# A change to a kernel

A Trainium2 kernel in Tile for eight cores. Each change is traced through the code before it is run; then its result is given, and at the end why.

## The inputs

From the reference program:

~~~python
kernel_name = 'mk_adj_preln_d1_adj_r2_b8da49'
_drawn_inputs = setup_float32
def setup_float32(seed: int=0):
    np.random.seed(seed)
    _w = jnp.asarray
    def _rec_inputs():
        import jax
        import jax.numpy as jnp
        _gk = jax.random.key(0)
        x = 7.22e-05 + 1 * jax.random.normal(jax.random.fold_in(_gk, 1), (32, 256, 1024), jnp.float32)
        _w = (1.0 + jnp.arange(256, dtype=jnp.float32)) ** (-0.5)
        _w = _w / _w.mean()
        _pij = jnp.clip(0.0078125 * _w[:, None] * _w[None, :], 0.0, 1.0)
        _a = jax.random.uniform(jax.random.fold_in(_gk, 2), (256, 256)) < _pij
        _a = jnp.logical_or(_a, jnp.swapaxes(_a, -1, -2))
        _a = jnp.logical_or(_a, jnp.eye(256, dtype=bool))
        _af = _a.astype(jnp.float32)
        _af = _af * jax.random.uniform(jax.random.fold_in(_gk, 3), (256, 256), jnp.float32, 0.05, 0.0885215)
        adj = _af
        return (x, adj)
    x, adj = _rec_inputs()
    def _L0_gnn_setup():
        import jax, jax.numpy as jnp
        import numpy as np
        B, S, N = (8, 256, 1024)
        HID = 256
        K = 8
        def _construct_adj(x, k):
            Bn, Sn, Nn = x.shape
            fv = x.mean(axis=1)
            nf = fv / jnp.linalg.norm(fv, axis=1, keepdims=True)
            sim = nf[:, :, None] * nf[:, None, :]
            kk = min(k, Nn - 1)
            _, idx = jax.lax.top_k(sim, kk + 1)
            idx = idx[..., 1:]
            b_ix = jnp.arange(Bn)[:, None, None]
            r_ix = jnp.arange(Nn)[None, :, None]
            adj = jnp.zeros((Bn, Nn, Nn), x.dtype).at[b_ix, r_ix, idx].set(1.0)
            adj = jnp.maximum(adj, jnp.swapaxes(adj, 1, 2))
            d = jnp.arange(Nn)
            adj = adj.at[:, d, d].set(1.0)
            return adj
        def _gc(x, adj, W, b):
            deg = adj.sum(axis=2, keepdims=True)
            deg = jnp.where(deg == 0, jnp.ones_like(deg), deg)
            h = x @ W.T + b
            return jnp.einsum('bij,bjh->bih', adj / deg, h)
        key = jax.random.key(0)
        k0, k1, k2 = jax.random.split(key, 3)
        x = jax.random.normal(k0, (B, S, N), jnp.float32)
        W1 = jax.random.normal(k1, (HID, S), jnp.float32) * 0.02
        b1 = jnp.zeros((HID,), jnp.float32)
        W2 = jax.random.normal(k2, (S, HID), jnp.float32) * 0.02
        b2 = jnp.zeros((S,), jnp.float32)
        return {'x': x, 'W1': W1, 'b1': b1, 'W2': W2, 'b2': b2}
    _L0_gnn_all = _L0_gnn_setup()
    _L0_gnn_in = {k: v for k, v in _L0_gnn_all.items() if k in ('b1', 'b2')}
    del _L0_gnn_all
    return {'x': x, 'adj': adj, 'L0_gnn_b1': _L0_gnn_in['b1'], 'L0_gnn_b2': _L0_gnn_in['b2']}
def setup_float32(seed=0):
    import zlib
    import numpy as np
    out = dict(_drawn_inputs(seed))
    spreads = {'L0_gnn_b1': (0.0, 0.555), 'L0_gnn_b2': (0.0, 0.1)}
    factors = {}
    for name, (base, spread) in spreads.items():
        noise = np.random.default_rng([zlib.crc32(name.encode()), seed]).standard_normal(out[name].shape)
        drawn = base * np.exp(spread * noise) if base else spread * noise
        out[name] = jnp.asarray(drawn.astype(out[name].dtype))
    for name, factor in factors.items():
        out[name] = (out[name] * factor).astype(out[name].dtype)
    return out
def setup_inputs():
    return {k: jnp.asarray(v).astype(jnp.bfloat16) for k, v in setup_float32(0).items()}
~~~

## The kernel

This version passes the check below.

~~~python
from concourse import mybir
from concourse.masks import make_identity
from concourse.replica_groups import (
    CoreAddress,
    get_dma_mask_from_physical,
    logical_to_physical_core_id,
)
ACT = mybir.ActivationFunctionType
OP = mybir.AluOpType
BF = mybir.dt.bfloat16
F32 = mybir.dt.float32
NB = 4
EPS = 1e-5
BIG = 1.0e30
LOWEST = -3.0e38
N_WARM = 7
SUB = 96
SETS = ([1, 1, 1, 1, 1, 2, 2, 3, 2, 2], [1, 2, 3, 2, 3, 2, 1], [3, 5, 4, 2], [3, 5, 4, 2])
OWN = (5, 1, 1, 1)
def input_shard_spec():
    return {"x": (("core_a", "core_b", "hbm"), None, None)}
def kernel(tc, ins, outs):
    nc = tc.nc
    x, adj, b1, b2 = ins["x"], ins["adj"], ins["L0_gnn_b1"], ins["L0_gnn_b2"]
    out = outs[0]
    v, s, g, t = nc.vector, nc.scalar, nc.gpsimd, nc.tensor
    with (
        tc.sbuf_pool(name="const", bufs=1) as cp,
        tc.sbuf_pool(name="big", bufs=1) as bp,
        tc.sbuf_pool(name="work", bufs=2) as wp,
        tc.psum_pool(name="pp", bufs=4) as pp,
        tc.psum_pool(name="pq", bufs=2) as pq,
        tc.psum_pool(name="sm", bufs=1) as sm,
    ):
        xs = [bp.tile([128, 2, 1024], BF, name=f"x{b}") for b in range(NB)]
        os_ = [bp.tile([128, 2, 2, 512], BF, name=f"o{b}") for b in range(NB)]
        recv = [bp.tile([128, 7, 2, 2, 512], BF, name=f"rv{b}") for b in range(NB)]
        w = cp.tile([128, 2, 256], BF, name="w")
        bb = cp.tile([128, 2, 2], BF, name="bb")
        ident = cp.tile([128, 128], BF, name="ident")
        delta = cp.tile([128, 8], F32, name="delta")
        eps81 = cp.tile([128, 1], F32, name="eps81")
        par = cp.tile([128, 4], BF, name="par")
        half = cp.tile([128, 128], F32, name="half")
        sel = cp.tile([128, 4, 128], BF, name="sel")
        tiny = cp.tile([128, 1], F32, name="tiny")
        zeros = cp.tile([128, 512], BF, name="zeros")
        bias = cp.tile([128, 2, 2], F32, name="bias")
        wt = cp.tile([128, 2, 256], BF, name="wt")
        ws = cp.tile([128, 2, 256], BF, name="ws")
        rz = [cp.tile([128, 2, 4, 32], BF, name=f"rz{i}") for i in range(2)]
        tri = [cp.tile([128, 9 if b else 15], F32, name=f"tri{b}") for b in range(NB)]
        junk = cp.tile([128, 512], BF, name="junk")
        mt2 = [cp.tile([128, 8, 2], BF, name=f"mt{i}") for i in range(2)]
        with (
            tc.manual_schedule(),
            tc.collective(
                replica_groups=[list(range(8))], shared_outs=[rv[:] for rv in recv], sems=sum(map(len, SETS))
            ) as cc,
        ):
            for st, h in ((0, 0), (1, 0), (0, 1), (1, 1)):
                nc.sync.dma_start(
                    out=xs[0][:, st, h * 512 : (h + 1) * 512],
                    in_=x[0, st * 128 : (st + 1) * 128, h * 512 : (h + 1) * 512],
                )
            nc.sync.dma_start(out=w[:], in_=adj.rearrange("(a p) n -> p a n", p=128))
            for b in range(1, NB):
                nc.sync.dma_start(out=xs[b][:], in_=x[b].rearrange("(a p) n -> p a n", p=128))
                if b == 1:
                    nc.sync.dma_start(out=bb[:, 0, :], in_=b1.rearrange("(a p) -> p a", p=128))
                    nc.sync.dma_start(out=bb[:, 1, :], in_=b2.rearrange("(a p) -> p a", p=128))
            v.memset(eps81[:], 81.0 * EPS)
            s.activation(out=tiny[:], in_=eps81[:], func=ACT.Sqrt)
            v.memset(zeros[:], 0.0)
            for i in range(2):
                v.memset(rz[i][:], 0.0)
                v.memset(mt2[i][:], 1.0)
            for b in range(NB):
                k = 6 if b else 12
                v.memset(tri[b][:, k : k + 1], 512.0 if b else 512.0 - SUB)
            v.memset(half[:], 0.5)
            make_identity(nc, ident[:])
            quad = ident[:].rearrange("p (i m) -> p i m", i=4)[:, :, 0:4]
            v.tensor_copy(out=delta[:].rearrange("p (h j) -> p h j", h=2), in_=quad[:, 0:4:2, :])
            with nc.allow_low_precision(reason="zeros and ones"):
                v.tensor_reduce(
                    out=par[:], in_=quad.rearrange("p i j -> p j i"), axis=mybir.AxisListType.X, op=OP.max
                )
            v.tensor_scalar(
                out=sel[:], in0=par[:].unsqueeze(2).to_broadcast([128, 4, 128]),
                scalar1=-BIG, scalar2=None, op0=OP.mult,
            )
            def warm(n):
                for _ in range(n):
                    wm = pq.tile([128, 512], F32, name="wm", tag="pq")
                    t.matmul(wm[:], zeros[:, 0:128], zeros[:], start=True, stop=True)
            warm(N_WARM)
            wtp = sm.tile([128, 2, 256], BF, name="wtp", tag="misc")
            class Batch:
                pass
            def begin(b):
                o = Batch()
                o.b, o.x, o.o = b, xs[b], os_[b]
                o.rz, o.mt, o.tri = rz[b % 2], mt2[b % 2], tri[b]
                o.st6 = wp.tile([128, 2, 6], F32, name="st6")
                o.nm = wp.tile([128, 1], F32, name="nm")
                o.mv = wp.tile([128, 2, 2], F32, name="mv")
                o.sd = wp.tile([128, 2], F32, name="sd")
                o.r = wp.tile([128, 2], F32, name="r")
                o.u = wp.tile([128, 2, 1024], BF, name="u")
                o.wr = wp.tile([128, 2, 256], BF, name="wr")
                return o
            def bn(o, st, h):
                dst = o.tri[:, 0:6] if st else o.st6[:, h, :]
                v.bn_stats(out=dst, in_=o.x[:, st, h * 512 : (h + 1) * 512])
            def mean_act(o):
                lo, k = (0, 7) if o.b else (SUB, 13)
                s.activation(
                    out=junk[:, lo:], in_=o.x[:, 1, lo:512], func=ACT.Identity, scale=1.0 / (512 - lo),
                    accum_out=o.tri[:, k : k + 1],
                )
                s.activation(out=o.nm[:], in_=o.tri[:, k : k + 1], func=ACT.Copy, scale=-1.0)
            def m2_act(o):
                lo, k = (0, 8) if o.b else (SUB, 14)
                s.activation(
                    out=junk[:, lo:], in_=o.x[:, 1, lo:512], func=ACT.Square, bias=o.nm[:],
                    accum_out=o.tri[:, k : k + 1],
                )
            def aggr(o, st):
                v.bn_aggr(out=o.mv[:, st, :], in_=o.tri[:] if st else o.st6[:])
            def mk_sd(o):
                s.activation(out=o.sd[:], in_=o.mv[:, :, 1], func=ACT.Sqrt, bias=eps81[:], scale=81.0)
            def mk_rz(o):
                with nc.allow_low_precision(reason="bf16 matmul operand"):
                    v.reciprocal(
                        out=o.rz[:].rearrange("p a j m -> p a (j m)")[:, :, 0:128:33],
                        in_=o.sd[:].unsqueeze(2).to_broadcast([128, 2, 4]),
                    )
            def mk_wr(o):
                v.reciprocal(out=o.r[:], in_=o.sd[:])
                for st in range(2):
                    s.activation(
                        out=o.wr[:, st, :], in_=wt[:, st, :], func=ACT.Copy, scale=o.r[:, st : st + 1]
                    )
            def mk_u(o, st):
                v.tensor_scalar(
                    out=o.u[:, st, :], in0=o.x[:, st, :], scalar1=o.mv[:, st, 0:1], scalar2=o.mv[:, st, 0:1],
                    op0=OP.max, op1=OP.subtract,
                )
            def mk_f8(o, st):
                for j in range(4):
                    for grp in range(4):
                        q = 4 * (grp // 2) + j
                        t.matmul(
                            o.f8[32 * grp : 32 * grp + 32, :], o.rz[:, st, j, :],
                            o.u[:, st, q * 128 : (q + 1) * 128],
                            start=(st == 0 and j == 0), stop=(st == 1 and j == 3),
                        )
            def mk_p1(o, st, h, kts=(0, 1)):
                for kt in kts:
                    if st == 0:
                        o.p1[kt, h] = pp.tile([128, 512], F32, name="p1", tag="pp")
                    t.matmul(
                        o.p1[kt, h][:], o.wr[:, st, kt * 128 : (kt + 1) * 128],
                        o.u[:, st, h * 512 : (h + 1) * 512],
                        start=(st == 0), stop=False, skip_group_check=True,
                    )
            def mk_ut(o, qq):
                pt = pq.tile([128, 2, 256], BF, name="pt", tag="pq")
                for i in range(2):
                    q = qq * 2 + i
                    for st in range(2):
                        t.transpose(
                            pt[:, i, st * 128 : (st + 1) * 128], o.u[:, st, q * 128 : (q + 1) * 128], ident[:]
                        )
                s.activation(out=o.ut[:, qq * 2 : qq * 2 + 2, :], in_=pt[:], func=ACT.Copy)
            def finish_u(o, prev):
                aggr(o, 1)
                mk_sd(o)
                mk_u(o, 0)
                mk_rz(o)
                mk_u(o, 1)
                if prev:
                    evac_act(prev, 0, 1)
                    evac_act(prev, 1, 1)
                    ship(prev.b)
                else:
                    s.activation(out=wt[:], in_=wtp[:], func=ACT.Copy)
                mk_wr(o)
                f8bank = sm.tile([128, 512], F32, name="f8", tag="f8")
                o.f8 = f8bank[:, 0:128]
                o.ft = f8bank[:, 128:136]
                o.qp = f8bank[:, 256:384]
                o.p1, o.p2 = {}, {}
                mk_f8(o, 0)
                mk_f8(o, 1)
            def add_x(o, so, h):
                pool, tag = (pq, "pq") if h == 0 else (pp, "pp")
                o.p2[so, h] = pool.tile([128, 512], F32, name="p2", tag=tag)
                t.matmul(
                    o.p2[so, h][:], ident[:], o.x[:, so, h * 512 : (h + 1) * 512],
                    start=True, stop=False, skip_group_check=True,
                )
            def topk(o, nxt):
                c16 = wp.tile([128, 16], F32, name="c16")
                f8s = wp.tile([128, 128], F32, name="f8s")
                f8b = wp.tile([128, 128], F32, name="f8b")
                v.max(out=c16[:, 0:8], in_=o.f8)
                v.match_replace(out=f8b[:], in_to_replace=c16[:, 0:8], in_values=o.f8, imm_value=LOWEST)
                s.activation(out=f8s[:], in_=o.f8, func=ACT.Copy)
                v.max(out=c16[:, 8:16], in_=f8b[:])
                dd = wp.tile([128, 8, 10], F32, name="dd")
                v.tensor_tensor(
                    out=dd[:], in0=c16[:, 0:10].unsqueeze(1).to_broadcast([128, 8, 10]),
                    in1=delta[:].unsqueeze(2).to_broadcast([128, 8, 10]), op=OP.mult,
                )
                misc = sm.tile([128, 512], F32, name="misc", tag="misc")
                rr = misc[:, 32:112]
                o.ss = misc[:, 128:132].rearrange("p (a b) -> p a b", a=2)
                o.e1p = misc[:, 160:162]
                o.cps = misc[:, 144:148].rearrange("p (a b) -> p a b", a=2)
                o.ut = wp.tile([128, 8, 256], BF, name="ut")
                mk_ut(o, 0)
                mk_ut(o, 1)
                mk_p1(o, 0, 0)
                mk_p1(o, 0, 1, (0,))
                mk_p1(o, 0, 1, (1,))
                t.matmul(rr, half[:], dd[:].rearrange("p a b -> p (a b)"), start=True, stop=True)
                t.matmul(o.ft, f8s[:], delta[:], start=True, stop=True)
                fts = wp.tile([128, 8], F32, name="fts")
                s.activation(out=fts[:], in_=o.ft, func=ACT.Copy)
                mk_ut(o, 2)
                mk_ut(o, 3)
                mk_p1(o, 1, 0)
                mk_p1(o, 1, 1, (0,))
                if nxt:
                    bn(nxt, 0, 0)
                v16 = wp.tile([128, 16], F32, name="v16")
                rb = wp.tile([128, 80], F32, name="rb")
                hi = wp.tile([128, 1], F32, name="hi")
                af = wp.tile([128, 8], F32, name="af")
                a8 = wp.tile([128, 128], F32, name="a8")
                o.m8 = wp.tile([128, 128], BF, name="m8")
                v.max(out=v16[:, 0:8], in_=rr)
                v.tensor_tensor(out=hi[:], in0=v16[:, 0:1], in1=v16[:, 1:2], op=OP.add)
                v.match_replace(out=rb[:], in_to_replace=v16[:, 0:8], in_values=rr, imm_value=LOWEST)
                v.scalar_tensor_tensor(
                    out=af[:], in0=fts[:], scalar=hi[:], in1=fts[:], op0=OP.is_lt, op1=OP.mult
                )
                v.max(out=v16[:, 8:16], in_=rb[:])
                v.tensor_scalar(
                    out=o.mt[:, :, 0], in0=af[:], scalar1=v16[:, 9:10], scalar2=v16[:, 8:9],
                    op0=OP.subtract, op1=OP.is_gt,
                )
                v.scalar_tensor_tensor(
                    out=a8[:], in0=f8s[:], scalar=hi[:], in1=f8s[:], op0=OP.is_lt, op1=OP.mult
                )
                v.tensor_scalar(
                    out=o.m8[:], in0=a8[:], scalar1=v16[:, 9:10], scalar2=v16[:, 8:9],
                    op0=OP.subtract, op1=OP.is_gt,
                )
                o.mb = wp.tile([128, 4, 128], BF, name="mb")
                g.tensor_tensor(
                    out=o.mb[:], in0=o.m8[:].unsqueeze(1).to_broadcast([128, 4, 128]),
                    in1=par[:].unsqueeze(2).to_broadcast([128, 4, 128]), op=OP.mult,
                )
            def add_rows(o, dst, lhs, rhs, grps, js=(0, 1, 2, 3)):
                for j in js:
                    for grp in grps:
                        h, a = grp // 2, grp % 2
                        rows = slice(32 * grp, 32 * grp + 32)
                        t.matmul(
                            dst[a, h][:, j * 128 : (j + 1) * 128], lhs(rows, j), rhs(rows, j),
                            start=False, stop=True, skip_group_check=True,
                        )
            def masked(o, nxt):
                for st in range(2):
                    for q in range(8):
                        t.matmul(
                            o.cps[:, st, :], o.ut[:, q, st * 128 : (st + 1) * 128], o.mt[:, q, :],
                            start=(q == 0), stop=(q == 7),
                        )
                cb = wp.tile([128, 2, 2], BF, name="cb")
                s.activation(out=cb[:], in_=o.cps, func=ACT.Copy)
                mask_rows = (o, o.p1, lambda r, j: sel[r, j, :], lambda r, j: o.m8[r, :])
                mk_p1(o, 1, 1, (1,))
                add_rows(*mask_rows, (0, 1), js=(0,))
                for kt in range(2):
                    for st in range(2):
                        t.matmul(
                            o.ss[:, kt, :], o.wr[:, st, kt * 128 : (kt + 1) * 128], cb[:, st, :],
                            start=(st == 0), stop=(st == 1),
                        )
                add_rows(*mask_rows, (0, 1), js=(1, 2, 3))
                add_rows(*mask_rows, (2, 3))
                add_x(o, 0, 0)
                if nxt:
                    bn(nxt, 1, 1)
                if o.b == 0:
                    s.activation(out=ws[:], in_=wt[:], func=ACT.Copy, scale=1.0 / 9.0)
            def layer1(o, nxt):
                o.d1 = wp.tile([128, 2], F32, name="d1")
                ht = wp.tile([128, 2], F32, name="ht")
                h8 = wp.tile([128, 2], BF, name="h8")
                wv = wp.tile([128, 2], F32, name="wv")
                o.e1 = wp.tile([128, 2], F32, name="e1")
                v.tensor_tensor(out=o.d1[:], in0=o.ss[:, :, 0], in1=bias[:, 0, :], op=OP.add)
                v.scalar_tensor_tensor(
                    out=ht[:], in0=o.ss[:, :, 1], scalar=9.0 / 1024.0, in1=bias[:, 0, :],
                    op0=OP.mult, op1=OP.add,
                )
                o.h1 = wp.tile([128, 2, 1024], BF, name="h1")
                sums = wp.tile([128, 2, 2], F32, name="sums")
                def relu(h):
                    s.activation(
                        out=o.h1[:, 0, h * 512 : (h + 1) * 512], in_=o.p1[0, h][:], func=ACT.Relu,
                        bias=o.d1[:, 0:1], accum_out=sums[:, 0, h : h + 1],
                    )
                    v.scalar_tensor_tensor(
                        out=o.h1[:, 1, h * 512 : (h + 1) * 512], in0=o.p1[1, h][:], scalar=o.d1[:, 1:2],
                        in1=zeros[:], op0=OP.add, op1=OP.max, accum_out=sums[:, 1, h : h + 1],
                    )
                g.tensor_scalar(out=h8[:], in0=ht[:], scalar1=0.0, scalar2=8.0, op0=OP.max, op1=OP.mult)
                g.tensor_scalar(
                    out=wv[:], in0=ht[:], scalar1=0.0, scalar2=8.0 * (9.0 / 1024.0 - 1.0), op0=OP.max, op1=OP.mult
                )
                relu(0)
                t0 = wp.tile([128, 2], F32, name="t0")
                t1 = wp.tile([128, 2], F32, name="t1")
                g.tensor_scalar(
                    out=t1[:], in0=sums[:, :, 0], scalar1=9.0 / 1024.0, scalar2=None, op0=OP.mult
                )
                g.tensor_tensor(out=t0[:], in0=t1[:], in1=wv[:], op=OP.add)
                relu(1)
                for so in range(2):
                    for kt in range(2):
                        t.matmul(
                            o.e1p[:, so : so + 1], ws[:, kt, so * 128 : (so + 1) * 128], h8[:, kt : kt + 1],
                            start=(kt == 0), stop=(kt == 1),
                        )
                v.tensor_tensor(out=o.e1[:], in0=o.e1p, in1=bias[:, 1, :], op=OP.add)
                v2 = wp.tile([128, 2], BF, name="v2")
                v.scalar_tensor_tensor(
                    out=v2[:], in0=sums[:, :, 1], scalar=9.0 / 1024.0, in1=t0[:], op0=OP.mult, op1=OP.add
                )
                if nxt:
                    bn(nxt, 0, 1)
                    aggr(nxt, 0)
                    mean_act(nxt)
                def mains(so, h, kts=(0, 1)):
                    fresh = (so, h) not in o.p2
                    if fresh:
                        pool, tag = (pq, "pq") if h == 0 else (pp, "pp")
                        o.p2[so, h] = pool.tile([128, 512], F32, name="p2", tag=tag)
                    for kt in kts:
                        t.matmul(
                            o.p2[so, h][:], ws[:, kt, so * 128 : (so + 1) * 128],
                            o.h1[:, kt, h * 512 : (h + 1) * 512],
                            start=fresh and kt == kts[0], stop=False, skip_group_check=True,
                        )
                mains(0, 0)
                mains(1, 0, (0,))
                if o.b == 0:
                    t.matmul(
                        o.p2[1, 0][:, 0:256], ident[:], o.x[:, 1, 0:256],
                        start=False, stop=False, skip_group_check=True,
                    )
                else:
                    add_x(o, 0, 1)
                for kt in range(2):
                    for grp in range(4):
                        a = grp % 2
                        t.matmul(
                            o.qp[32 * grp : 32 * grp + 32, :], v2[:, kt : kt + 1].to_broadcast([128, 32]),
                            ws[:, kt, a * 128 : (a + 1) * 128],
                            start=(kt == 0), stop=(kt == 1),
                        )
                qs = wp.tile([128, 128], BF, name="qs")
                s.activation(out=qs[:], in_=o.qp, func=ACT.Copy)
                if nxt:
                    m2_act(nxt)
                mains(1, 0, (1,))
                if o.b == 0:
                    add_rows(o, o.p2, lambda r, j: qs[r, :], lambda r, j: o.mb[r, j, :], (0,))
                    add_rows(o, o.p2, lambda r, j: qs[r, :], lambda r, j: o.mb[r, j, :], (1,))
                    add_x(o, 0, 1)
                else:
                    add_rows(o, o.p2, lambda r, j: qs[r, :], lambda r, j: o.mb[r, j, :], (0, 1))
                mains(0, 1)
                if o.b < NB - 1:
                    add_x(o, 1, 1)
                mains(1, 1)
                add_rows(o, o.p2, lambda r, j: qs[r, :], lambda r, j: o.mb[r, j, :], (2, 3))
            def evac_act(o, so, h):
                s.activation(
                    out=o.o[:, h, so, :], in_=o.p2[so, h][:], func=ACT.Identity, bias=o.e1[:, so : so + 1]
                )
            def evac_dve(o, so, h):
                v.scalar_tensor_tensor(
                    out=o.o[:, h, so, :], in0=o.p2[so, h][:], scalar=o.e1[:, so : so + 1],
                    in1=o.x[:, so, h * 512 : (h + 1) * 512], op0=OP.add, op1=OP.add,
                )
            def evac_quarters(o):
                for so in range(2):
                    s.activation(
                        out=o.o[:, 0, so, 0:256], in_=o.p2[so, 0][:, 0:256], func=ACT.Identity,
                        bias=o.e1[:, so : so + 1],
                    )
                    if so == 0:
                        v.tensor_scalar(
                            out=o.o[:, 0, so, 256:512], in0=o.p2[so, 0][:, 256:512],
                            scalar1=o.e1[:, so : so + 1], scalar2=None, op0=OP.add,
                        )
                    else:
                        v.scalar_tensor_tensor(
                            out=o.o[:, 0, so, 256:512], in0=o.p2[so, 0][:, 256:512],
                            scalar=o.e1[:, so : so + 1], in1=o.x[:, so, 256:512], op0=OP.add, op1=OP.add,
                        )
            def ship(b):
                for arm in tc.SwitchCoreId([mybir.EngineType.Pool, mybir.EngineType.SP], n=128):
                    me = arm.logical % 8
                    base = arm.logical - me
                    phys = [logical_to_physical_core_id(base + q, arm.node_id_4) for q in range(8)]
                    masks = [get_dma_mask_from_physical(phys[q], phys[0]) for q in range(8)]
                    near = [q for q in range(1, 8) if masks[q].bit_count() == 16]
                    far = [q for q in range(1, 8) if q not in near]
                    line = [(q, h) for h in range(2) for q in near + far]
                    if len(near) == 3:
                        n0, n1, n2 = near
                        f0, f1, f2, f3 = far
                        line = [
                            (n0, 0), (n1, 0), (f0, 0), (f1, 0), (f2, 0), (n0, 1), (n2, 0),
                            (f0, 1), (f1, 1), (f3, 0), (n1, 1), (f2, 1), (n2, 1), (f3, 1),
                        ]
                    whole = slice(0, 2)
                    pieces = [(q, h, whole) for q, h in line]
                    mine = [(0, whole), (1, whole)]
                    if b == 0:
                        parts = [slice(0, 1), slice(1, 2)]
                        pieces = [(q, h, p) for q, h in line[:2] for p in parts] + pieces[2:]
                        mine = [(0, p) for p in parts] + mine[1:]
                    slot = sum(map(len, SETS[:b]))
                    sets, at = [], 0
                    for n in SETS[b]:
                        sets.append(pieces[at : at + n])
                        at += n
                    def put(row, h, p, src):
                        nc.sync.dma_start(
                            out=out[row, p.start * 128 : p.stop * 128, h * 512 : (h + 1) * 512].rearrange(
                                "(a p) n -> p a n", p=128
                            ),
                            in_=src,
                        )
                    if me == 0:
                        if b == 0:
                            cc.wait_entry_barrier(synchronizes=[])
                        for h, p in mine[:-1]:
                            put(b, h, p, os_[b][:, h, p])
                        for k, group in enumerate(sets):
                            if k == OWN[b]:
                                put(b, 1, whole, os_[b][:, 1])
                            cc.wait_inc(
                                cc.sems[slot + k], sum(masks[q].bit_count() for q, h, p in group),
                                acquire=[recv[b][:, q - 1, h, p] for q, h, p in group],
                            )
                            for q, h, p in group:
                                put(q * NB + b, h, p, recv[b][:, q - 1, h, p])
                    else:
                        dst = CoreAddress.from_physical(phys[0])
                        todo = [(k, h, p) for k, group in enumerate(sets) for q, h, p in group if q == me]
                        for k, h, p in todo:
                            cc.remote_dma(
                                recv[b][:, me - 1, h, p], os_[b][:, h, p], remote_sem=cc.sems[slot + k],
                                pid=dst.pnc, routing_id=dst.rid, dma_engine_mask=masks[me],
                            )
            o = begin(0)
            bn(o, 0, 0)
            mean_act(o)
            m2_act(o)
            v.bn_stats(out=o.tri[:, 6:12], in_=o.x[:, 1, 0:SUB])
            bn(o, 0, 1)
            bn(o, 1, 1)
            aggr(o, 0)
            for a in range(2):
                for c in range(2):
                    t.transpose(
                        wtp[:, c, a * 128 : (a + 1) * 128], w[:, a, c * 128 : (c + 1) * 128], ident[:]
                    )
            warm(3)
            prev = None
            for b in range(NB):
                nxt = begin(b + 1) if b + 1 < NB else None
                finish_u(o, prev)
                topk(o, nxt)
                if b == 0:
                    v.tensor_copy(out=bias[:], in_=bb[:])
                masked(o, nxt)
                layer1(o, nxt)
                if b == 0:
                    evac_quarters(o)
                else:
                    evac_act(o, 0, 0)
                    evac_dve(o, 1, 0)
                if not nxt:
                    evac_act(o, 0, 1)
                    evac_dve(o, 1, 1)
                    ship(b)
                prev, o = o, nxt
~~~

## The check

Each version is built for the chip and then run in the instruction-level simulator with its race detector on. The run must end, and the outputs must be finite and agree with the reference within bounds. A version can fail by a data race, a semaphore race, a deadlock, NaN or inf, wrong values, a read of memory that it has not written, or a refusal by the build. The simulator fills memory that was never written with NaN and refuses most reads of bytes that still belong to an earlier tile. Tile gives a tile its slot at its first write; tiles of one tag take their slots in the order in which the code first writes them, while other ready work may be reordered; a deadlock over slots is found when the kernel is built.

## Change 1, to the kernel above

~~~diff
--- before.py
+++ after.py
@@ -225,24 +225,27 @@
                 mk_p1(o, 0, 0)
                 mk_p1(o, 0, 1, (0,))
                 mk_p1(o, 0, 1, (1,))
+                mk_p1(o, 1, 0, (0,))
                 t.matmul(rr, half[:], dd[:].rearrange("p a b -> p (a b)"), start=True, stop=True)
                 t.matmul(o.ft, f8s[:], delta[:], start=True, stop=True)
                 fts = wp.tile([128, 8], F32, name="fts")
                 s.activation(out=fts[:], in_=o.ft, func=ACT.Copy)
                 mk_ut(o, 2)
                 mk_ut(o, 3)
-                mk_p1(o, 1, 0)
-                mk_p1(o, 1, 1, (0,))
+                mk_p1(o, 1, 0, (1,))
+                mk_p1(o, 1, 1)
                 if nxt:
                     bn(nxt, 0, 0)
                 v16 = wp.tile([128, 16], F32, name="v16")
                 rb = wp.tile([128, 80], F32, name="rb")
                 hi = wp.tile([128, 1], F32, name="hi")
                 af = wp.tile([128, 8], F32, name="af")
+                lo = wp.tile([128, 1], F32, name="lo")
                 a8 = wp.tile([128, 128], F32, name="a8")
                 o.m8 = wp.tile([128, 128], BF, name="m8")
                 v.max(out=v16[:, 0:8], in_=rr)
                 v.tensor_tensor(out=hi[:], in0=v16[:, 0:1], in1=v16[:, 1:2], op=OP.add)
+                g.tensor_scalar(out=a8[:], in0=f8s[:], scalar1=hi[:], scalar2=None, op0=OP.is_lt)
                 v.match_replace(out=rb[:], in_to_replace=v16[:, 0:8], in_values=rr, imm_value=LOWEST)
                 v.scalar_tensor_tensor(
                     out=af[:], in0=fts[:], scalar=hi[:], in1=fts[:], op0=OP.is_lt, op1=OP.mult
@@ -252,12 +255,11 @@
                     out=o.mt[:, :, 0], in0=af[:], scalar1=v16[:, 9:10], scalar2=v16[:, 8:9],
                     op0=OP.subtract, op1=OP.is_gt,
                 )
+                v.tensor_tensor(out=lo[:], in0=v16[:, 8:9], in1=v16[:, 9:10], op=OP.add)
+                if o.b == 0:
+                    v.tensor_copy(out=bias[:], in_=bb[:])
                 v.scalar_tensor_tensor(
-                    out=a8[:], in0=f8s[:], scalar=hi[:], in1=f8s[:], op0=OP.is_lt, op1=OP.mult
-                )
-                v.tensor_scalar(
-                    out=o.m8[:], in0=a8[:], scalar1=v16[:, 9:10], scalar2=v16[:, 8:9],
-                    op0=OP.subtract, op1=OP.is_gt,
+                    out=o.m8[:], in0=f8s[:], scalar=lo[:], in1=a8[:], op0=OP.is_gt, op1=OP.mult
                 )
                 o.mb = wp.tile([128, 4, 128], BF, name="mb")
                 g.tensor_tensor(
@@ -283,16 +285,13 @@
                 cb = wp.tile([128, 2, 2], BF, name="cb")
                 s.activation(out=cb[:], in_=o.cps, func=ACT.Copy)
                 mask_rows = (o, o.p1, lambda r, j: sel[r, j, :], lambda r, j: o.m8[r, :])
-                mk_p1(o, 1, 1, (1,))
-                add_rows(*mask_rows, (0, 1), js=(0,))
+                add_rows(*mask_rows, (0, 1, 2, 3))
                 for kt in range(2):
                     for st in range(2):
                         t.matmul(
                             o.ss[:, kt, :], o.wr[:, st, kt * 128 : (kt + 1) * 128], cb[:, st, :],
                             start=(st == 0), stop=(st == 1),
                         )
-                add_rows(*mask_rows, (0, 1), js=(1, 2, 3))
-                add_rows(*mask_rows, (2, 3))
                 add_x(o, 0, 0)
                 if nxt:
                     bn(nxt, 1, 1)
@@ -360,13 +359,7 @@
                         )
                 mains(0, 0)
                 mains(1, 0, (0,))
-                if o.b == 0:
-                    t.matmul(
-                        o.p2[1, 0][:, 0:256], ident[:], o.x[:, 1, 0:256],
-                        start=False, stop=False, skip_group_check=True,
-                    )
-                else:
-                    add_x(o, 0, 1)
+                add_x(o, 0, 1)
                 for kt in range(2):
                     for grp in range(4):
                         a = grp % 2
@@ -380,12 +373,7 @@
                 if nxt:
                     m2_act(nxt)
                 mains(1, 0, (1,))
-                if o.b == 0:
-                    add_rows(o, o.p2, lambda r, j: qs[r, :], lambda r, j: o.mb[r, j, :], (0,))
-                    add_rows(o, o.p2, lambda r, j: qs[r, :], lambda r, j: o.mb[r, j, :], (1,))
-                    add_x(o, 0, 1)
-                else:
-                    add_rows(o, o.p2, lambda r, j: qs[r, :], lambda r, j: o.mb[r, j, :], (0, 1))
+                add_rows(o, o.p2, lambda r, j: qs[r, :], lambda r, j: o.mb[r, j, :], (0, 1))
                 mains(0, 1)
                 if o.b < NB - 1:
                     add_x(o, 1, 1)
@@ -401,21 +389,14 @@
                     in1=o.x[:, so, h * 512 : (h + 1) * 512], op0=OP.add, op1=OP.add,
                 )
             def evac_quarters(o):
-                for so in range(2):
+                for c in (slice(0, 256), slice(256, 512)):
                     s.activation(
-                        out=o.o[:, 0, so, 0:256], in_=o.p2[so, 0][:, 0:256], func=ACT.Identity,
-                        bias=o.e1[:, so : so + 1],
-                    )
-                    if so == 0:
-                        v.tensor_scalar(
-                            out=o.o[:, 0, so, 256:512], in0=o.p2[so, 0][:, 256:512],
-                            scalar1=o.e1[:, so : so + 1], scalar2=None, op0=OP.add,
-                        )
-                    else:
-                        v.scalar_tensor_tensor(
-                            out=o.o[:, 0, so, 256:512], in0=o.p2[so, 0][:, 256:512],
-                            scalar=o.e1[:, so : so + 1], in1=o.x[:, so, 256:512], op0=OP.add, op1=OP.add,
-                        )
+                        out=o.o[:, 0, 0, c], in_=o.p2[0, 0][:, c], func=ACT.Identity, bias=o.e1[:, 0:1]
+                    )
+                    v.scalar_tensor_tensor(
+                        out=o.o[:, 0, 1, c], in0=o.p2[1, 0][:, c], scalar=o.e1[:, 1:2],
+                        in1=o.x[:, 1, c], op0=OP.add, op1=OP.add,
+                    )
             def ship(b):
                 for arm in tc.SwitchCoreId([mybir.EngineType.Pool, mybir.EngineType.SP], n=128):
                     me = arm.logical % 8
@@ -432,11 +413,11 @@
                             (n0, 0), (n1, 0), (f0, 0), (f1, 0), (f2, 0), (n0, 1), (n2, 0),
                             (f0, 1), (f1, 1), (f3, 0), (n1, 1), (f2, 1), (n2, 1), (f3, 1),
                         ]
-                    whole = slice(0, 2)
+                    whole = slice(0, 512)
                     pieces = [(q, h, whole) for q, h in line]
                     mine = [(0, whole), (1, whole)]
                     if b == 0:
-                        parts = [slice(0, 1), slice(1, 2)]
+                        parts = [slice(0, 256), slice(256, 512)]
                         pieces = [(q, h, p) for q, h in line[:2] for p in parts] + pieces[2:]
                         mine = [(0, p) for p in parts] + mine[1:]
                     slot = sum(map(len, SETS[:b]))
@@ -446,7 +427,7 @@
                         at += n
                     def put(row, h, p, src):
                         nc.sync.dma_start(
-                            out=out[row, p.start * 128 : p.stop * 128, h * 512 : (h + 1) * 512].rearrange(
+                            out=out[row, :, h * 512 + p.start : h * 512 + p.stop].rearrange(
                                 "(a p) n -> p a n", p=128
                             ),
                             in_=src,
@@ -455,22 +436,22 @@
                         if b == 0:
                             cc.wait_entry_barrier(synchronizes=[])
                         for h, p in mine[:-1]:
-                            put(b, h, p, os_[b][:, h, p])
+                            put(b, h, p, os_[b][:, h, :, p])
                         for k, group in enumerate(sets):
                             if k == OWN[b]:
                                 put(b, 1, whole, os_[b][:, 1])
                             cc.wait_inc(
                                 cc.sems[slot + k], sum(masks[q].bit_count() for q, h, p in group),
-                                acquire=[recv[b][:, q - 1, h, p] for q, h, p in group],
+                                acquire=[recv[b][:, q - 1, h, :, p] for q, h, p in group],
                             )
                             for q, h, p in group:
-                                put(q * NB + b, h, p, recv[b][:, q - 1, h, p])
+                                put(q * NB + b, h, p, recv[b][:, q - 1, h, :, p])
                     else:
                         dst = CoreAddress.from_physical(phys[0])
                         todo = [(k, h, p) for k, group in enumerate(sets) for q, h, p in group if q == me]
                         for k, h, p in todo:
                             cc.remote_dma(
-                                recv[b][:, me - 1, h, p], os_[b][:, h, p], remote_sem=cc.sems[slot + k],
+                                recv[b][:, me - 1, h, :, p], os_[b][:, h, :, p], remote_sem=cc.sems[slot + k],
                                 pid=dst.pnc, routing_id=dst.rid, dma_engine_mask=masks[me],
                             )
             o = begin(0)
@@ -492,8 +473,6 @@
                 nxt = begin(b + 1) if b + 1 < NB else None
                 finish_u(o, prev)
                 topk(o, nxt)
-                if b == 0:
-                    v.tensor_copy(out=bias[:], in_=bb[:])
                 masked(o, nxt)
                 layer1(o, nxt)
                 if b == 0:
~~~

### Trace

1. The diff, hunk by hunk.
 - `topk`: `mk_p1(o, 1, 0, (0,))` moves ahead of the `rr` matmul. Later `mk_p1(o, 1, 0, (1,))` and `mk_p1(o, 1, 1)` follow (tag `pp`).
 - `topk`: new tile `lo` (tag `lo`, 4 bytes), and a Pool op writes `a8`.
 - `topk`: `lo` is summed on VectorE, the `bias` copy comes in, and `m8` is formed by one `scalar_tensor_tensor`.
 - `masked`: all four row groups are added before `o.ss`.
 - `layer1`: batch 0 takes the path of the others. The half-width identity matmul into `p2[1, 0]` goes.
 - `evac_quarters`: the loop runs over column halves, ScalarE for `so` 0 and VectorE for `so` 1.
 - `ship`: batch 0's split moves from the `so` dim to columns (`os_`, `recv`, `out`, `cc.sems`).
 - Main loop: the old `bias` copy goes.

2. Does the reordering of `mk_p1` keep each accumulation whole? First writes with `st == 0` are `p1[0,0]`, `p1[1,0]`, `p1[0,1]`, `p1[1,1]`, in that order, before and after: four tiles for `bufs=4`. The `st == 1` calls are now (kt 0, h 0), then (1,0), (0,1), (1,1): each pair once. Each has `start=(st == 0)`, so bits are cleared only by the first. The `pt` transposes between them lie in `pq` banks, and the Trainium skill's PSUM page limits a clear to the bank written. All four sums are complete before `masked`.

3. The new Pool op: `g.tensor_scalar(out=a8[:], in0=f8s[:], scalar1=hi[:], ..., op0=OP.is_lt)`. All three are SBUF fp32 tiles, so the rule that GpSimd cannot touch PSUM is kept. `f8s` is written by ScalarE's Copy of `o.f8`. `hi` is written by the VectorE add on the line before. Both are tracked tiles, so Tile puts a wait on each. `a8` is read by VectorE and no longer written there. Its neighbour on Pool is the `mb` product, which reads `m8`, written on VectorE after `a8`, so no Pool-to-Pool read exists here.

4. Could Pool stand in `ship(prev.b)` while VectorE waits for `a8`, closing a cycle? On a sender, Pool needs `os_[prev]`, written by evacuations issued ahead of `topk`. On core 0 a `wait_inc` may need senders' arrivals. The senders' printed lines wait for nothing core 0 does in later compute. The only reverse tie is the entry barrier, whose signal does not come from batch work in these lines. Stalling is possible; a cycle is not.

5. Is the new mask the same set? `rr` holds half of each candidate, so `hi` is the midpoint of ranks 1 and 2, and `lo = v16[8]+v16[9]` the midpoint of ranks 9 and 10. Old: `(f8s<hi)*f8s - v16[9] > v16[8]`. New: `(f8s > lo) * a8` with `a8` 1 or 0. An element at or above `hi` gives 0 in both, the old one because the midpoint is a positive norm. Rank 9 exceeds the midpoint, rank 10 does not. The two forms differ only by rounding when ranks 9 and 10 are a unit or so apart. `mt` keeps the old form, and would disagree only in that case. Eight neighbours remain.

6. `v16[:, 8:16]` is written by `v.max(...)` before the sum that makes `lo`. That write stands above the `mt` op, so the new sum reads written bytes. `scalar_tensor_tensor` has `f8s` and `a8` in SBUF, both from partition 0, so no quadrant mismatch arises. The output is bf16 0 or 1, exact.

7. `bias`: it is written under `o.b == 0` inside the first `topk`. First reads are in `layer1` of batch 0 (`o.d1`). `bb` came by DMA. The copy still precedes every read, and later batches reuse the const tile.

8. `add_rows(*mask_rows, (0, 1, 2, 3))`. The skill's PSUM page warns that two row tiles must not write one bank together. For j=0: group 0 goes to `p1[0,0]`, 1 to `p1[1,0]`, 2 to `p1[0,1]`, 3 to `p1[1,1]`. For j=1 the same map at columns 128 to 255, and likewise at j=3, columns 384 to 511. So a bank meets one row group only. `o.ss` comes later in bank `misc`, after `cb` is read from `o.cps`; its `start` clears bits of sums already finished.

9. `layer1`, batch 0. `add_x(o, 0, 1)` takes the fifth `pp` slot in order, that of `p1[0,0]`, released by ScalarE's relu(0). `mains(0, 0)` before it already needed that relu's `h1`. Next first write of a `pp` tile is `p2[1,1]` by `add_x(o, 1, 1)`, in the slot of `p1[1,0]`, read by VectorE's relu(0). No slot wait depends on a later PE instruction. `p2[1,0]` starts in `mains(1, 0, (0,))` and gets kt 1 and group 1 without `start`.

10. Is `x` added exactly once in batch 0? `so` 0, h 0: `add_x(o, 0, 0)` in `masked`, and ScalarE adds only `e1`. `so` 1, h 0: the removed matmul added columns 0 to 255; now `in1=o.x[:, 1, c]` covers 0:256 and 256:512. h 1: `add_x` for both `so`, then `evac_act` for both. Once everywhere. The engines read separate banks, `p2[0,0]` and `p2[1,0]`.

11. `ship`. For b=0, `p = slice(0, 256)`: `os_[0][:, h, :, p]` is [128, 2, 256]; `recv[0][:, q-1, h, :, p]` the same; `out[row, :, h*512 : h*512+256]` rearranged is also [128, 2, 256]. Row `a*128+p` matches `so = a`. For `whole = slice(0, 512)`, both sides are [128, 2, 512], as is `os_[b][:, 1]`. Batch 0 has 4 + 12 = 16 pieces, and `SETS[0]` sums to 16, so `sems` indices stand. The wait still sums one mask count per piece, the same count its sender posts.

12. Do column pieces overlap in `recv`? Piece 0 covers 0:256 and piece 1 256:512 of both `so` rows. Core 0 may read piece 0 while piece 1 lands. Their spans interleave, yet no byte is shared; a tracker that goes by spans would add waits, not lose them. Partition stays dim 0, and inner steps stay within the row. Each innermost run is 512 bytes, which meets the DMA page's minimum.

13. Weighed: every sum, mask and piece closed. The riskiest new access is the strided read of `recv[b][:, q - 1, h, :, p]` beside its neighbour's arrival; `parts = [slice(0, 256), slice(256, 512)]` with one `wait_inc` per set closes it. Second is the Pool compare with a pointer scalar, whose operands are legal SBUF fp32. The forecast is a pass.

Verdict before the run: it passes the check (chance of passing: 86 in 100).

### Result

The version was refused by the build.

~~~text
AssertionError: expected contiguous dims after the partition dim: ap=[[2048, 128], [512, 2], [1, 256]]
~~~

## Trying a fix

The message refuses an access pattern whose dims after the partition are not contiguous. Its 2048 is the partition row of an `os_` tile, `[128, 2, 2, 512]`; a `recv` row has 14336 elements. `[512, 2], [1, 256]` is `os_[b][:, h, :, p]` with a 256-column `p`, so the likely refusing call is the `cc.remote_dma` of batch 0. The line `parts = [slice(0, 256), slice(256, 512)]` set it off: two runs of 256 lie 512 apart, in `recv` too. The old `so` parts were single runs. A repair can make each column half one run at both ends. Storing batch 0's `h` 0 block as (column half, `so`, 256) does so for source, target and `acquire` alike, with the counts unchanged; two sends per piece would double the counts and leave interleaved reads. `put` then has to unpack that block.

~~~diff
--- before.py
+++ after.py
@@ -390,10 +390,10 @@
                 )
             def evac_quarters(o):
-                for c in (slice(0, 256), slice(256, 512)):
+                for i, c in enumerate((slice(0, 256), slice(256, 512))):
                     s.activation(
-                        out=o.o[:, 0, 0, c], in_=o.p2[0, 0][:, c], func=ACT.Identity, bias=o.e1[:, 0:1]
+                        out=o.o[:, 0, i, 0:256], in_=o.p2[0, 0][:, c], func=ACT.Identity, bias=o.e1[:, 0:1]
                     )
                     v.scalar_tensor_tensor(
-                        out=o.o[:, 0, 1, c], in0=o.p2[1, 0][:, c], scalar=o.e1[:, 1:2],
+                        out=o.o[:, 0, i, 256:512], in0=o.p2[1, 0][:, c], scalar=o.e1[:, 1:2],
                         in1=o.x[:, 1, c], op0=OP.add, op1=OP.add,
                     )
@@ -414,9 +414,9 @@
                             (f0, 1), (f1, 1), (f3, 0), (n1, 1), (f2, 1), (n2, 1), (f3, 1),
                         ]
-                    whole = slice(0, 512)
+                    whole = slice(0, 2)
                     pieces = [(q, h, whole) for q, h in line]
                     mine = [(0, whole), (1, whole)]
                     if b == 0:
-                        parts = [slice(0, 256), slice(256, 512)]
+                        parts = [slice(0, 1), slice(1, 2)]
                         pieces = [(q, h, p) for q, h in line[:2] for p in parts] + pieces[2:]
                         mine = [(0, p) for p in parts] + mine[1:]
@@ -427,6 +427,15 @@
                         at += n
                     def put(row, h, p, src):
+                        if b == 0 and h == 0:
+                            for c in range(p.start, p.stop):
+                                nc.sync.dma_start(
+                                    out=out[row, :, c * 256 : (c + 1) * 256].rearrange(
+                                        "(a p) n -> p a n", p=128
+                                    ),
+                                    in_=src[:, c - p.start, :].rearrange("p (a n) -> p a n", a=2),
+                                )
+                            return
                         nc.sync.dma_start(
-                            out=out[row, :, h * 512 + p.start : h * 512 + p.stop].rearrange(
+                            out=out[row, p.start * 128 : p.stop * 128, h * 512 : (h + 1) * 512].rearrange(
                                 "(a p) n -> p a n", p=128
                             ),
@@ -437,5 +446,5 @@
                             cc.wait_entry_barrier(synchronizes=[])
                         for h, p in mine[:-1]:
-                            put(b, h, p, os_[b][:, h, :, p])
+                            put(b, h, p, os_[b][:, h, p])
                         for k, group in enumerate(sets):
                             if k == OWN[b]:
@@ -443,8 +452,8 @@
                             cc.wait_inc(
                                 cc.sems[slot + k], sum(masks[q].bit_count() for q, h, p in group),
-                                acquire=[recv[b][:, q - 1, h, :, p] for q, h, p in group],
+                                acquire=[recv[b][:, q - 1, h, p] for q, h, p in group],
                             )
                             for q, h, p in group:
-                                put(q * NB + b, h, p, recv[b][:, q - 1, h, :, p])
+                                put(q * NB + b, h, p, recv[b][:, q - 1, h, p])
                     else:
                         dst = CoreAddress.from_physical(phys[0])
@@ -452,5 +461,5 @@
                         for k, h, p in todo:
                             cc.remote_dma(
-                                recv[b][:, me - 1, h, :, p], os_[b][:, h, :, p], remote_sem=cc.sems[slot + k],
+                                recv[b][:, me - 1, h, p], os_[b][:, h, p], remote_sem=cc.sems[slot + k],
                                 pid=dst.pnc, routing_id=dst.rid, dma_engine_mask=masks[me],
                             )
~~~

Each remote piece is again one run of 512 or 1024 elements per partition, so the contiguity assertion is met at both ends. Piece i still needs both engines' writes of column half i, and the 16 pieces and their counts stand. New risk lies in `put`: a whole `h` 0 piece becomes two local DMAs, and a swapped axis would give wrong values. The first refusal may also have hidden a fault in the Pool compare or the mask. A pass is likely. Chance of passing: 85 in 100.

The patched version passed the check.

The run confirms that single runs at both ends pass the build, and that `put` unpacks the block with right values; the patched version was not run on a chip. It does not confirm which call refused the pattern: the try says "likely". The patch cures the fault and keeps the split by column halves and the announced counts. It costs one more local DMA per whole `h` 0 piece of batch 0, two where there was one.

## Why change 1 failed

The deciding rule comes from the message: after the partition dim the pattern must be contiguous, so an outer step must equal the run inside it. The message names no call, and `put` took the same source, so that the rule is the send's is likely, not shown. Before the change every send kept full rows of `so`, each half following the last without a gap.

On a chip. The build refuses this version, so no program exists and nothing reaches a chip.

The trace in hindsight. Step 11 went wrong. It found "`os_[0][:, h, :, p]` is [128, 2, 256]; `recv[0][:, q-1, h, :, p]` the same" and compared shapes only, never steps. Step 12 even noted that "Their spans interleave" and "inner steps stay within the row", then applied the DMA page's size minimum, without asking whether `cc.remote_dma` takes such a pattern. The printed tile shape gives the steps, and the code before the change sent only contiguous runs.

Step 4 treats `wait_inc` as something that could hold an engine. By default it only declares a count, and later accesses of the `acquire` buffers wait. Its finding of no cycle stands, on core 0 for that simpler reason.

Step 13 held that "every sum, mask and piece closed", which the column pieces of batch 0 did not: the build refused their pattern. It ranked the strided `recv` read as riskiest. The layout behind that read was the place to look, but for its steps at the build, not for the neighbour's arrival. The run of the patched version showed no second fault: the Pool compare, the new mask and the reordered sums passed with it.

To carry over. When a change re-slices what `cc.remote_dma` sends, write out the steps of both operands after the partition dim, not just their shapes: a column slice under a kept outer dim stops being one contiguous run, though the shapes at both ends still match.
